# A change to a kernel

A Trainium2 kernel in raw Bass. Each change is traced through the code before it is run; then its result is given, and at the end why.

## The inputs

From the reference program:

~~~python
kernel_name = 'mk_recurrent_d1_jaxref_r8_8e566e'
~~~

The reference program's inputs, by name, type and shape:

~~~text
L0_attn_inputs: float32 [8, 512, 128]
L0_attn_W_qkv: float32 [128, 4096]
L0_attn_W_out: float32 [2048, 128]
L0_ffn_gate_w: float32 [128, 8]
L0_ffn_gate_b: float32 [8]
L0_ffn_w1: float32 [8, 128, 512]
L0_ffn_b1: float32 [8, 512]
L0_ffn_w2: float32 [8, 512, 128]
L0_ffn_b2: float32 [8, 128]
~~~

## The kernel

This version passes the check below. Parts that the changes do not touch are left out, as marked.

~~~python
from contextlib import ExitStack
import numpy as np
import concourse.bass as bass
from concourse import mybir
F32 = mybir.dt.float32
F16 = mybir.dt.float16
U32 = mybir.dt.uint32
BF16 = mybir.dt.bfloat16
ALU = mybir.AluOpType
ACT = mybir.ActivationFunctionType
AX_X = mybir.AxisListType.X
P = 128
NB, SEQ, D = 8, 512, 128
TOK = NB * SEQ
NT = TOK // P
# ... lines 16 to 18 left out
HQ, HKV, DH = 32, 16, 64
# ... lines 20 to 27 left out
SLOTS = 2
GB = SLOTS * NG
BODIES = NB * HKV // SLOTS
HALF = BODIES // 2
# ... lines 32 to 40 left out
UNROLL = 2
G_USERS = [
    [
        [("Q1", 1), ("K0", 2), ("O0", -2)],
        [("V0", 1), ("Q0", 2), ("C0", 1)],
    ],
    [
        [("Q1", 1), ("K0", 2), ("O0", -2)],
        [("V0", 1), ("Q0", 2), ("C0", 1)],
    ],
]
ORDER = [
    {
        "PE": [
            ("S0", 0, 0), ("M1", 1, 3), ("P9", -1, 5), ("S1", 0, 7), ("S2", 0, 11), ("Q1", 1, 14), ("M2", 1, 19),
            ("V0", 1, 20), ("S3", 0, 25), ("S4", 0, 28), ("M3", 1, 32), ("K0", 2, 34), ("S5", 0, 38), ("P0", 0, 41),
            ("P1", 0, 44), ("P2", 0, 47), ("M4", 1, 49), ("S6", 0, 51), ("S7", 0, 55), ("P3", 0, 58), ("P4", 0, 61),
            ("Q0", 2, 63), ("M5", 1, 68), ("S8", 0, 69), ("S9", 0, 72), ("O0", -2, 76), ("C0", 1, 85),
            ("M0", 2, 87), ("P5", 0, 89), ("P6", 0, 92), ("P7", 0, 94), ("P8", 0, 97),
        ],
        "ACT": [
            ("E0", 0, 5), ("E1", 0, 13), ("E2", 0, 17), ("Q1", 1, 22), ("A1", -1, 26), ("E3", 0, 30), ("E4", 0, 34),
            ("V0", 1, 38), ("K0", 2, 41), ("R0", 2, 45), ("E5", 0, 47), ("W0", 1, 51), ("E6", 0, 57), ("E7", 0, 61),
            ("Q0", 2, 70), ("A0", 0, 74), ("E8", 0, 77), ("E9", 0, 81), ("C0", 1, 89), ("C1", 1, 98),
        ],
        "DVE": [
            ("O0", -3, 0), ("B2", 1, 7), ("B3", 1, 12), ("N1", -1, 17), ("B4", 1, 23), ("B5", 1, 26), ("Q1", 1, 28),
            ("A1", -1, 33), ("B6", 1, 37), ("B7", 1, 42), ("V0", 1, 46), ("K0", 2, 50), ("B8", 1, 55),
            ("B9", 1, 60), ("N0", 0, 65), ("B10", 1, 72), ("B11", 1, 74), ("Q0", 2, 77), ("A0", 0, 81),
            ("B0", 2, 91), ("B1", 2, 95),
        ],
        "POOL": [
            ("D0", 0, 1), ("L0", 0, 10), ("D1", 0, 18), ("I0", 1, 24), ("L1", 0, 28), ("L2", 0, 35), ("L3", 0, 42),
            ("L4", 0, 49), ("L5", 0, 57), ("L6", 0, 65), ("L7", 0, 72), ("L8", 0, 82), ("W0", 1, 90),
            ("L9", 0, 94),
        ],
        "SP": [
            ("W0", 1, 4), ("A0", -1, 13), ("Q0", 1, 33), ("K0", 2, 55), ("A1", -1, 64), ("Q1", 1, 78),
# ... lines 79 to 81 left out
    {
        "PE": [
            ("S0", 0, 0), ("P9", -1, 3), ("S1", 0, 5), ("Q1", 1, 9), ("M2", 1, 13), ("S2", 0, 15), ("V0", 1, 18),
            ("S3", 0, 23), ("M3", 1, 26), ("S4", 0, 28), ("K0", 2, 32), ("S5", 0, 36), ("P0", 0, 39), ("P1", 0, 42),
            ("P2", 0, 44), ("P3", 0, 47), ("M4", 1, 49), ("S6", 0, 52), ("S7", 0, 55), ("P4", 0, 59), ("Q0", 2, 61),
            ("M5", 1, 66), ("S8", 0, 67), ("S9", 0, 70), ("O0", -2, 74), ("M0", 2, 83), ("C0", 1, 85),
            ("P5", 0, 87), ("P6", 0, 90), ("P7", 0, 92), ("P8", 0, 95), ("M1", 2, 97),
        ],
        "ACT": [
            ("E0", 0, 5), ("E1", 0, 10), ("Q1", 1, 15), ("E2", 0, 20), ("A1", -1, 25), ("E3", 0, 29), ("F0", 0, 33),
            ("V0", 1, 35), ("K0", 2, 38), ("T0", -3, 38), ("E4", 0, 42), ("F1", 0, 46), ("E5", 0, 48), ("E6", 0, 57), ("E7", 0, 61),
            ("Q0", 2, 67), ("A0", 0, 72), ("E8", 0, 75), ("E9", 0, 79), ("C0", 1, 89), ("C1", 1, 98),
        ],
        "DVE": [
            ("B2", 1, 1), ("B3", 1, 6), ("N1", -1, 11), ("B4", 1, 18), ("B5", 1, 20), ("Q1", 1, 23), ("A1", -1, 30),
            ("B6", 1, 35), ("B7", 1, 39), ("K0", 2, 43), ("V0", 1, 48), ("B8", 1, 54), ("B9", 1, 59), ("N0", 0, 64),
            ("B10", 1, 70), ("B11", 1, 73), ("Q0", 2, 75), ("A0", 0, 80), ("B0", 2, 87), ("B1", 2, 92),
            ("O0", -2, 96),
        ],
        "POOL": [
            ("L0", 0, 10), ("U2", -4, 10), ("L1", 0, 18), ("G0", -1, 25), ("L2", 0, 27), ("U0", -3, 27), ("L3", 0, 34), ("I0", 1, 41),
            ("L4", 0, 47), ("L5", 0, 56), ("U1", -3, 56), ("L6", 0, 63), ("D0", 1, 70), ("L7", 0, 77), ("L8", 0, 84),
            ("L9", 0, 91), ("D1", 1, 98),
        ],
        "SP": [
            ("A0", -1, 2), ("Q0", 1, 33), ("K0", 2, 51), ("A1", -1, 60), ("H0", -4, 60), ("Q1", 1, 76), ("K1", 2, 93),
# ... lines 108 to 110 left out
AHEAD = {"PE": ("K0", "Q0", "Q1", "V0"), "ACT": ("K0", "Q0", "Q1", "V0"), "DVE": ("K0", "Q0", "Q1", "V0"),
         "SP": ("K0", "K1", "Q0", "Q1"), "POOL": ()}
# ... lines 113 to 115 left out
def build(nc, x, w_qkv, w_out, gate_w, gate_b, w1, b1, w2, b2, out):
    slopes = [float(s) for s in alibi_slopes()]
    ctx = ExitStack()
    with ctx:
# ... lines 120 to 160 left out
        top = sb("top", [P, 8, NT], F32)
# ... lines 162 to 173 left out
        row_now = [sb(f"row_now{at}", [P, 2 * D], F16) for at in range(3)]
        xg_more = sb("xg_more", [P, LOAD * BT * 2 * P], F16)
        slot_now = [sb(f"slot_now{at}", [P, 2], U32) for at in range(3)]
# ... lines 177 to 198 left out
        spread = [sb(f"spread{par}", [P, QT, P], F16) for par in range(UNROLL)]
# ... lines 200 to 222 left out
        names = """x0 x1 x2 x3 wq0 wq1 wo sm ident consts small
            stat rstd norm xnD xnA xtr xhi xlo b1tr b1 gate gate_w whi wlo wo_hi wo_lo numbered attz var topexp gap
# ... lines 225 to 238 left out
            for h in range(2):
                s[f"peak{sl}{h}"] = sem(f"s_peak{sl}{h}")
        block = ctx.enter_context(nc.Block())
        def upper(ap):
            return ap.bitcast(BF16).rearrange("p (c two) -> p c two", two=2)[:, :, 1]
        def need(eng, name, value):
            if not (isinstance(value, int) and value <= 0):
                eng.wait_ge(s[name], value)
        def group_done(eng, step, n, u):
            need(eng, f"{step}{u % NG}", n * SLOTS + u // NG + 1)
        def slot_scored(eng, n, sl):
            group_done(eng, "scored", n, sl * NG + NG - 1)
        bodies_of_half = [0, HALF]
        def one_window(engine_name, tasks, w, lo, hi, phase, late=(), part=None):
            table = ORDER[lo // HALF][engine_name]
            for name, off, at in table:
                n = w + off
                if name[0] not in tasks or name == "O0" and n in late or (isinstance(w, int) and not lo <= n < hi):
                    continue
                if isinstance(w, int) and n == lo and name in AHEAD[engine_name]:
                    continue
                if part is not None and FILL_AT.get(name, at) * part[1] // 100 != part[0]:
                    continue
# ... lines 262 to 272 stand in the diff
            bodies_of_half[:] = lo, hi
            for name in AHEAD[engine_name]:
                tasks[name[0]](lo, lo % UNROLL, int(name[1:]))
        def enter_bodies(engine_name, tasks, lo, hi):
            bodies_of_half[:] = lo, hi
            for w in (lo - 2, lo - 1):
                one_window(engine_name, tasks, w, lo, hi, w)
        def run_bodies(eng, engine_name, tasks, lo, hi):
            start, end = lo + (max(TWICE) + UNROLL if lo == 0 else 2 * UNROLL), hi - (2 * UNROLL if lo == 0 else UNROLL)
            for w in range(lo, start):
                one_window(engine_name, tasks, w, lo, hi, w)
            with eng.Fori(start // UNROLL, end // UNROLL) as i_:
                for c in range(UNROLL):
                    one_window(engine_name, tasks, i_ * UNROLL + c, lo, hi, c)
            for w in range(end, hi):
                one_window(engine_name, tasks, w, lo, hi, w)
        def leave_bodies(engine_name, tasks, lo, hi, late=()):
            for w in (hi, hi + 1, hi + 2):
                one_window(engine_name, tasks, w, lo, hi, w, late)
        LATE_O = [w + next(off for name, off, _ in ORDER[0]["PE"] if name == "O0") for w in (HALF, HALF + 1, HALF + 2)]
        LATE_O = [n for n in LATE_O if n < HALF]
        def begin_half(engine_name, tasks, lo, hi, b):
            bodies_of_half[:] = lo, hi
            blocks = (STEPS - FILL_FROM) * STEP * PARTS
            apart = 2
            for i, name in enumerate(AHEAD[engine_name]):
                if apart * i == b:
                    tasks[name[0]](lo, lo % UNROLL, int(name[1:]))
            b -= apart * len(AHEAD["PE"])
            each = (blocks - apart * len(AHEAD["PE"])) // 2
# ... lines 303 to 332 left out
        L, t1, one1, L2, one2, cw = (lg[:, i, :, :] for i in range(6))
        rank_of, total_of = L, t1[:, 0, :]
        def over_e(a):
            return a.unsqueeze(2).to_broadcast([P, NT, E])
        ev = eidx[:, :].unsqueeze(1).to_broadcast([P, NT, E])
        RANK = E * FC
        M_ps, S_ps, O_ps, G_ps = ps[0:2], ps[2:4], ps[4:6], ps[6:8]
        def bank_of(name):
            users_of = G_USERS[bodies_of_half[0] // HALF]
            return next(G_ps[b] for b, users in enumerate(users_of) if name in [user for user, _ in users])
        def bank_free(n, name):
            users = next(users for users in G_USERS[bodies_of_half[0] // HALF] if name in [user for user, _ in users])
            i = [user for user, _ in users].index(name)
            for back in range(1, len(users) + 1):
                user, off = users[i - back]
                body = n + off - users[i][1] - (1 if back > i else 0)
                if isinstance(body, int) and not bodies_of_half[0] <= body < bodies_of_half[1]:
                    continue
                last_reader = {"Q0": "ql0", "Q1": "ql1", "K0": "kl", "V0": "vl", "O0": "acc", "C0": f"crow{SLOTS - 1}"}[user]
                need(nc.tensor, last_reader, body + 1)
                return
        LAST = NT - QT
        def finishes(n):
            return not isinstance(n, int) or n - HALF < LAST
        def pair_of(n, par):
# ... lines 358 to 364 stand in the diff
                return [(n - FIRST_SENT + len(TWICE), par, (n - FIRST_SENT) // UNROLL)]
            if n not in SENDERS:
                return []
            t = n - FIRST_SENT + len([b for b in TWICE if b <= n])
            more = [(t - 1, UNROLL, TWICE.index(n))] if n in TWICE else []
            return more + [(t, n % UNROLL, (n - FIRST_SENT) // UNROLL)]
        def x_bank(q):
            return ps[4] if q == 0 else ps[q % 4]
        def round_of(j):
            sl, j = divmod(j, NR * 2)
            return sl, j // 2, j % 2
        def v_bank():
            return bank_of("V0")[:, :].rearrange("p (t c) -> p t c", t=QT)
        def kv_head(n, sl):
            return bass.ds(pair_index(n) * SLOTS + sl, 1)
        def pair_index(n):
            return n % PAIRS
        sums = outs[:, :].rearrange("p (h x) -> p h x", h=2)[:, :, 0:QT * (DH + 1)]\
            .rearrange("p h (t c) -> p h t c", c=DH + 1)
        def values_of(sl):
            return sums[:, :, :, OUT_COL[sl]:OUT_COL[sl] + DH]
        def by_head(m):
# ... lines 387 to 394 left out
        def _(sp):
# ... lines 396 to 447 left out
            stacks = {"Q": stack_queries, "K": stack_keys, "A": turn_out}
            go_ahead("SP", stacks, 0, HALF)
# ... lines 450 to 455 left out
            enter_bodies("SP", {**stacks, "W": load_weights}, 0, HALF)
            run_bodies(sp, "SP", {**stacks, "W": load_weights}, 0, HALF)
# ... lines 458 to 463 left out
                block_done(sp, "yout", j, c)
                rows = slot_y[bass.ds((j * STEP + c // LOAD * LOAD) * BLK, LOAD * BLK), :]
                k = c % LOAD * BT
                sp.dma_start(rows.rearrange("(q k) d -> q k d", k=LOAD * BT)[:, k:k + BT, :], y_sb[:, c % 2, :, :])                  .then_inc(s[f"ystore{c % 2}"], 16)
            def loads_and_stores(j, c):
                if c % 2 == 1 and (not isinstance(j, int) or j < STEPS - 1):
                    load(j, c // 2 + 2)
                store(j, c - 1)
            for at in range(UNROLL):
                sp.wait_ge(s[f"sent{at}"], len([n for n in SENDERS if n % UNROLL == at]) * 32)
            sp.wait_ge(s[f"sent{UNROLL}"], len(TWICE) * 32)
            load(0, 0)
            leave_bodies("SP", {**stacks, "W": load_weights}, 0, HALF)
            load(0, 1)
            for c in range(1, STEP):
                loads_and_stores(0, c)
            for i_ in range(1, FILL_FROM):
                for c in range(STEP):
                    loads_and_stores(i_, c)
            for j in range(FILL_FROM, STEPS):
                for c in range(STEP):
                    loads_and_stores(j, c)
# ... lines 486 to 492 stand in the diff
                    t, pairs = pair_of(n, par)
                    sp.wait_ge(s["fin"], pairs)
                    sp.nop(nofuse=True)
                    sp.dma_start(ot[:, bass.ds(t, 2), :], X[:, bass.ds(t, 2), :]).then_inc(s["outd"], 16)
# ... lines 497 to 503 stand in the diff
            sp.dma_start(ot[:, LAST:LAST + QT // 2, :], X[:, LAST:LAST + QT // 2, :]).then_inc(s["outd"], 16)
            sp.wait_ge(s["outd"], (LAST // 2 + 2) * 16)
        @block.gpsimd
        def _(pool):
            pool.memset(ident[:, :], 0.0).then_inc(s["small"], 1)
            pool.wait_ge(s["small"], 1)
            pool.affine_select(out=ident[:, :], in_=ident[:, :], compare_op=ALU.not_equal, fill=1.0,
                               base=0, pattern=[[-1, P]], channel_multiplier=1).then_inc(s["ident"], 1)
            pool.iota(kmask[:, :], [[1, SEQ]], base=-(SEQ - P), channel_multiplier=0,
                      allow_small_or_imprecise_dtypes=True).then_inc(s["small"], 1)
            pool.wait_ge(s["small"], 2)
            pool.affine_select(out=kmask[:, :], in_=kmask[:, :], compare_op=ALU.is_ge, fill=-BIG,
                               base=SEQ - P, pattern=[[-1, SEQ]], channel_multiplier=1).then_inc(s["consts"], 1)
            pool.tensor_copy(ident16[:, :], ident[:, :]).then_inc(s["rows"], 1)
            pool.memset(late_k[:, :], HIDE_K).then_inc(s["rows"], 1)
            pool.memset(late_q[:, :], 0.0).then_inc(s["rows"], 1)
            rows = 3
            def row(ins):
                nonlocal rows
                rows += 1
                ins.then_inc(s["rows"], 1)
                pool.wait_ge(s["rows"], rows)
# ... lines 526 to 557 left out
            for par in range(UNROLL):
# ... lines 559 to 576 left out
            def in_between(k):
# ... lines 578 to 590 left out
                name, body = FIRST_ONES["POOL"][k + O_STEPS]
                group_done(pool, "lo", body, int(name[1:]))
                if k == 4:
                    lo = b2_row[32:33, :, :]
                    ins = pool.tensor_tensor(lo, b2v[32:33], lo, ALU.subtract)
                elif k % 2 == 0:
                    ins = pool.tensor_scalar(v, v, WS, 1.0, ALU.mult, ALU.mult)
                else:
                    ins = pool.tensor_copy(b2_row[row:row + 1, :, :], v)
                ins.then_inc(s["small"], 1)
                pool.wait_ge(s["small"], 5 + k)
            def indices(t, at):
                pool.tensor_copy(slot_now[at][:, :].unsqueeze(2), slot_of[:, :, bass.ds(t, 1)]).then_inc(s["ready"], 1)
            def slots(at, k):
                return bass.IndirectOffsetOnAxis(ap=slot_now[at][:, k:k + 1], axis=0)
            def send_ready(n, par, _):
                for t, at, used in sent_with(n, par):
                    if isinstance(t, int) and t == 0:
                        pool.wait_ge(s["routed"], 1)
                        pool.wait_ge(s["zeros"], 16 * ZERO_DMAS)
                    need(pool, f"sent{at}", used * 32)
                    pool.wait_ge(s["rhi"], t + 1)
                    pool.tensor_tensor(row_now[at][:, D:2 * D], mix[:, bass.ds(t, 1), :].rearrange("p a d -> p (a d)"),
# ... lines 614 to 623 stand in the diff
            def fetch_ready(n, par, _):
                t = n - HALF
                need(pool, "added", t - 1)
                indices(t, par)
            def fetch(n, par, k):
                t = n - HALF
                pool.wait_ge(s["ready"], HALF * 2 + t + 1)
                pool.nop(nofuse=True)
                pool.indirect_dma_start(y_now[k][par][:, :], None, slot_y[:, :], slots(par, k)).then_inc(s[f"got{k}{par}"], 16)
            def lo_part(n, _, u):
                group_done(pool, "exp", n, u)
                r = u % NG
                pool.tensor_tensor(t_lo[r], t_p[r], upper(t_p[r]), ALU.subtract).then_inc(s[f"lo{u % NG}"], 1)
            def weights_lo(n, _par, _):
                pool.wait_ge(s["w_hi"], n + 1)
                pool.tensor_tensor(wx_chunk(wx_lo, n), wx_raw[:, :, :].rearrange("p a d -> p (a d)"),
                                   wx_chunk(wx_hi, n), ALU.subtract).then_inc(s["w_lo"], 1)
            LAST_ADDS = (BODIES - 2, BODIES - 1)
            def add_or_leave(n, par, _):
                if not isinstance(n, int) or n not in LAST_ADDS:
                    add_expert(n, par, 0)
            def add_expert(n, par, _):
                t = n - HALF
# ... lines 647 to 650 left out
            sends = {"L": lo_part, "I": send_ready, "D": send, "W": weights_lo}
            enter_bodies("POOL", sends, 0, HALF)
            run_bodies(pool, "POOL", {**sends, "Y": in_between}, 0, HALF)
            leave_bodies("POOL", sends, 0, HALF)
            for k in range(2):
                pool.wait_ge(s[f"ystore{k}"], NBLK // 2 * 16)
            def finish(n, par, k):
# ... lines 658 to 666 left out
                elif k == 1:
# ... lines 668 to 676 left out
            def finish_or_leave(n, par, k):
                if not isinstance(n, int) or (n, k) != (HALF + LAST - 1, 2):
                    finish(n, par, k)
            fetches = {"L": lo_part, "I": fetch_ready, "D": fetch, "G": add_or_leave, "U": finish_or_leave}
            enter_bodies("POOL", fetches, HALF, BODIES)
            run_bodies(pool, "POOL", fetches, HALF, BODIES)
            leave_bodies("POOL", fetches, HALF, BODIES)
            for n in LAST_ADDS:
                add_expert(n, n % UNROLL, 0)
# ... lines 686 to 690 left out
        def _(pe):
# ... lines 692 to 703 left out
            def queries(n, _, sl):
                bank_free(n, f"Q{sl}")
                if isinstance(n, int) and n == 0:
# ... lines 707 to 711 left out
            def keys(n, _par, _):
                bank_free(n, "K0")
                if isinstance(n, int) and n == 0:
# ... lines 715 to 720 left out
            def vals(n, _par, _):
                bank_free(n, "V0")
                if isinstance(n, int) and n == 0:
# ... lines 724 to 731 left out
            def rough(n, par, j):
# ... lines 733 to 740 left out
                if isinstance(n, int) and n == 0 and j == 0:
# ... lines 742 to 749 left out
            def turn_shifts(n, par, _):
                bank_free(n, "C0")
# ... lines 752 to 754 left out
                for i in range(QT):
                    mm = pe.matmul(bank_of("C0")[:, i * P:(i + 1) * P], spread[par][:, i, :], ident16[:, :],
                                   start=True, stop=True)
                mm.then_inc(s["turnc"], 1)
            def scores(n, par, u):
# ... lines 760 to 764 left out
                if isinstance(n, int) and n == 0 and u == 0:
                    pe.wait_ge(s["copied"], 16 * len(COPIES))
                for h, kt, c0 in GROUPS[u % NG]:
                    d = S_ps[u % 2][:, c0:c0 + (QT - kt) * P]
                    at, seen = slice(kt * P, (kt + 1) * P), slice(kt * P, SEQ)
                    k, q = k_st[par][sl], q_st[sl][h]
                    pe.matmul(d, k[:, 0, at], q[:, 0, seen], start=(c0 == 0), stop=False, skip_group_check=True)
                    pe.matmul(d[:, 0:P], k[:, 1, at], q[:, 1, at], start=False, stop=True, skip_group_check=True)
                    if kt < QT - 1:
                        far = slice(0, MARKS)
                        pe.matmul(d[:, P:], k[far, 1, at], q[far, 1, (kt + 1) * P:SEQ], start=False, stop=True,
# ... lines 776 to 780 left out
            def values(n, par, u):
                sl, r = u // NG, u % NG
                if isinstance(n, int) and n == 0:
# ... lines 784 to 805 left out
            def project(n, par, _):
                bank_free(n, "O0")
                if isinstance(n, int) and n == 0:
# ... lines 809 to 839 left out
                pe.matmul(d, xT_hi[:, tok], gw16[:, 1, :], start=False, stop=False)
                pe.matmul(d, xT_lo[:, tok], gw16[:, 1, :], start=False, stop=False)
                mm = pe.matmul(d, xT_lo[:, tok], gw16[:, 0, :], start=False, stop=True)
                if t == NT - 1:
                    mm.then_inc(s["gate"], 1)
            for q in range(1, NB):
                if q > 4:
                    pe.wait_ge(s["xlo"], q - 3)
                turn_inputs(q)
                if q == 4:
                    pe.wait_ge(s["gate_w"], 1)
                if q >= 4:
                    gate_products(q - 4)
            for q in range(NB - 4, NB):
                gate_products(q)
            def ranks(_):
                pe.wait_ge(s["picked"], 1)
                pe.wait_ge(s["b1"], 1)
                rank = ps[4][:, RANK:RANK + (NT + 1) * E]
                pe.matmul(rank, tri[:, :], chosen[:, :, :].rearrange("p t e -> p (t e)"), start=True, stop=False,
                          skip_group_check=True)
                for t in range(NT):
                    mm = pe.matmul(rank[:, (t + 1) * E:].rearrange("p (t e) -> p t e", e=E), ones[:, :],
# ... lines 863 to 870 stand in the diff
            pe.wait_ge(s["w_lo"], HALF)
            def hidden(j, c, e, g):
                if g == 0:
                    need(pe, f"xload{c // LOAD % 2}", (j + c // STEP + 1) * 16)
                block_done(pe, f"gelu{g}", j, c - 1)
                k = c % LOAD * BT
                x_hi, x_lo = (xgT[c // LOAD % 2][:, k:k + BT, part, :] for part in range(2))
                for i in range(FC // PARTS):
                    w = bass.ds(e * FC + g * (FC // PARTS) + i, 1)
                    mm = three(S_ps[g][:, i * BLK:(i + 1) * BLK].rearrange("p (k q) -> p k q", k=BT),
                               wx_hi[:, w, 0, :].rearrange("p a d -> p (a d)"),
                               wx_lo[:, w, 0, :].rearrange("p a d -> p (a d)"), x_hi, x_lo)
                mm.then_inc(s[f"hmm{g}"], 1)
            def down(j, c, e, g):
                y = O_ps[c % 2][:, 0:BT * D]
                if g == 0:
                    block_done(pe, "yout", j, c - 2)
                    pe.matmul(y.rearrange("p (t d) -> p t d", d=D), ones[:, :],
                              b2_row[:, bass.ds(e, 1), :].to_broadcast([P, BT, D]), start=True, stop=False,
                              skip_group_check=True)
                block_done(pe, f"hlo{g}", j, c)
                for f in range(g * (FC // PARTS), (g + 1) * (FC // PARTS)):
                    w = bass.ds(e * FC + f, 1)
# ... lines 894 to 922 left out
            for n in LATE_O[:-1]:
                project(n, n % UNROLL, 0)
            for sl in range(SLOTS):
                pe.wait_ge(s[f"al{sl}"], HALF)
            for c in range(STEP):
                for g in range(PARTS):
                    step_of(0, c, g)
                for n in {2: LATE_O[-1:]}.get(c, ()):
                    project(n, n % UNROLL, 0)
# ... lines 932 to 943 left out
            for j in range(FILL_FROM, STEPS):
                for c in range(STEP):
                    for g in range(PARTS):
                        step_of(j, c, g)
                        begin_half("PE", tasks, HALF, BODIES, fill_part(j, c, g))
# ... lines 949 to 951 left out
            run_bodies(pe, "PE", tasks, HALF, BODIES)
            leave_bodies("PE", tasks, HALF, BODIES)
        @block.scalar
        def _(act):
# ... lines 956 to 982 left out
            def gates(n, par, _):
# ... lines 984 to 993 left out
            def out_hi(n, _, sl):
                if isinstance(n, int) and (n, sl) == (HALF - 1, 1):
                    act.preload_act_table(ACT.Gelu)
                act.wait_ge(s[f"nrm{sl}"], n + 1)
                need(act, f"ta{sl}", n * 16)
                if isinstance(n, int) and (n, sl) == (HALF, 0):
# ... lines 1000 to 1002 left out
            def shifts(n, _, sl):
                act.wait_ge(s["turnc"], n + 1)
                group_done(act, "scored", n - 1, sl * NG + NG - 1)
                for h in range(2):
                    ins = act.copy(q_st[sl][h][DH:DH + 1, 1, :], bank_of("C0")[SHIFT[sl][h]:SHIFT[sl][h] + 1, :])
                ins.then_inc(s[f"crow{sl}"], 1)
            def exponentials(n, _, u):
# ... lines 1010 to 1014 left out
                for h, c0, c1 in parts:
                    e = act.activation(t_p[r][:, c0:c1], S_ps[u % 2][:, c0:c1], ACT.Exp,
                                       scale=slope[:, bass.ds(pair_index(n) * 2 * SLOTS + sl * 2 + h, 1)])
                e.then_inc(s[f"exp{r}"], 1)
            def weigh(n, par, k):
                t = n - HALF
                act.wait_ge(s[f"got{k}{par}"], (t // UNROLL + 1) * 16)
                y = y_now[k][par][:, :]
                to = mix[:, bass.ds(t, 1), :].rearrange("p a d -> p (a d)") if k == 0 else y
                act.activation(to, y, ACT.Copy, scale=top[:, 6 + k, bass.ds(t, 1)]).then_inc(s[f"weighed{k}"], 1)
            def weights_hi(n, _par, _):
# ... lines 1026 to 1029 left out
            def send_hi(n, par, _):
                for t, at, used in sent_with(n, par):
                    need(act, f"sent{at}", used * 32)
                    act.copy(row_now[at][:, 0:D], mix[:, bass.ds(t, 1), :].rearrange("p a d -> p (a d)"))\
# ... lines 1034 to 1038 left out
            turned_hi(0)
            split_hi(Q_PART)
            bodies_of_half[:] = 0, HALF
            act.wait_ge(s["wlo"], V_PART + 1)
            k_hi_part(0, 0, 0)
            act.wait_ge(s["scales"], HQ)
            for sl in range(SLOTS):
                q_hi(0, 0, sl)
            v_hi_part(0, 0, 0)
            roots(1, QT, NT)
            act.preload_act_table(ACT.Exp)
            act.wait_ge(s["norm"], 1)
            norm_odd(1)
            for q in range(1, NB):
                if q + 1 < NB:
                    norm_odd(q + 1)
                turned_hi(q)
            act.wait_ge(s["wo"], 16)
            act.activation(wo_hi[:, :, :].rearrange("p j d -> p (j d)"), wo_in, ACT.Copy, scale=WS)
            act.activation(wo_in, wo_in, ACT.Copy, scale=WS).then_inc(s["wo_hi"], 1)
            act.wait_ge(s["b1tr"], 1)
            act.copy(b1T[:, :], ps[4][:, 0:E * FC]).then_inc(s["b1"], 1)
            def keep_ranks(_):
# ... lines 1062 to 1072 stand in the diff
            def number(b):
                if b % WORD == 0:
                    act.reg_load(word[b // WORD % 2], blk_word[0:1, b // WORD:b // WORD + 1])
                act.reg_alu(expert[b % 2], word[b // WORD % 2], 3 * (b % WORD), ALU.logical_shift_right)
                act.reg_alu(expert[b % 2], expert[b % 2], E - 1, ALU.bitwise_and)
            def gelus(j, c, g):
                e = act.snap(expert[c % 2], min_val=0, max_val=E - 1)
                block_done(act, f"hmm{g}", j, c)
                block_done(act, f"hlo{g}", j, c - 2)
                for i in range(FC // PARTS):
                    f = g * (FC // PARTS) + i
                    ins = act.activation(h32[:, c % 2, f * BLK:(f + 1) * BLK], S_ps[g][:, i * BLK:(i + 1) * BLK],
                                         ACT.Gelu, bias=b1T[:, bass.ds(e * FC + f, 1)], scale=1.0 / WS)
                ins.then_inc(s[f"gelu{g}"], 1)
                if g == 0 and j * STEP + c + 1 < NBLK:
                    number(j * STEP + c + 1)
            def outputs(j, c):
                block_done(act, "ymm", j, c)
                store_done(act, j, c - 2)
                act.copy(y_sb[:, c % 2, :, :].rearrange("p t d -> p (t d)"), O_ps[c % 2][:, 0:BT * D])                   .then_inc(s["yout"], 1)
            act.wait_ge(s["numbered"], 1)
            number(0)
            for c in range(STEP):
                for g in range(PARTS):
                    gelus(0, c, g)
                if c == 1:
                    act.wait_ge(s["ta0"], HALF * 16)
                if c > 0:
                    outputs(0, c - 1)
            for i_ in range(1, FILL_FROM):
                for c in range(STEP):
                    for g in range(PARTS):
                        gelus(i_, c, g)
                    outputs(i_, c - 1)
            for j in range(FILL_FROM, STEPS):
                for c in range(STEP):
                    for g in range(PARTS):
# ... lines 1110 to 1121 stand in the diff
            act.wait_ge(s["tangent"], LAST // 2 + 1)
            act.activation(g_last[:, :], g_last[:, :], ACT.Identity, bias=half[:, 0:1], scale=0.5).then_inc(s["sigmoid"], 1)
            act.wait_ge(s["fin_last"], 2)
            act.dma_start(ot[:, LAST + QT // 2:NT, :], X[:, LAST + QT // 2:NT, :]).then_inc(s["outd"], 16)
        @block.vector
        def _(dve):
            nvec = 0
            def small(ins):
                nonlocal nvec
                nvec += 1
                ins.then_inc(s["stat"], 1)
                dve.wait_ge(s["stat"], nvec)
            for h in range(HQ):
                rows = slice(64 * (h % 2), 64 * (h % 2) + 64)
                dve.memset(qscale[rows, h // 2:h // 2 + 1], DH ** -0.5 / WS / slopes[h]).then_inc(s["scales"], 1)
            def statistics(t0, t1):
                nonlocal nvec
                for t in range(t0, t1):
                    dve.wait_ge(s[f"x{t // 8}"], 16)
                    dve.bn_stats(stats[:, t, :], X[:, t, :]).then_inc(s["stat"], 1)
                    nvec += 1
            def scales_of(k, t0, t1):
                dve.wait_ge(s["stat"], nvec)
# ... lines 1145 to 1161 left out
                                      ALU.subtract, ALU.mult).then_inc(s["xnD"], 1)
            def turned_lo(q):
                dve.wait_ge(s["xhi"], q + 1)
                cols = slice(q * SEQ, (q + 1) * SEQ)
                dve.tensor_tensor(xT_lo[:, cols], x_bank(q), xT_hi[:, cols], ALU.subtract).then_inc(s["xlo"], 1)
            def of_value(src, val):
                small(dve.tensor_reduce(val, src, AX_X, ALU.max))
                small(dve.tensor_tensor(t1, src, over_e(val), ALU.is_lt))
            def of_index(idx):
                small(dve.scalar_tensor_tensor(out=t1, in0=t1, scalar=float(E), in1=ev, op0=ALU.mult, op1=ALU.add))
                small(dve.tensor_reduce(idx, t1, AX_X, ALU.min))
            def choose(k):
                if k == 0:
                    dve.wait_ge(s["consts"], 9)
                    dve.wait_ge(s["gate"], 1)
                    small(dve.scalar_tensor_tensor(out=L, in0=ps[5][:, 0:NT * E].rearrange("p (t e) -> p t e", e=E),
                                                   scalar=1.0 / WS, in1=gb[:, :].unsqueeze(1).to_broadcast([P, NT, E]),
                                                   op0=ALU.mult, op1=ALU.add))
                    small(dve.tensor_reduce(top[:, 0, :], L, AX_X, ALU.max))
                elif k == 1:
                    small(dve.tensor_tensor(t1, L, over_e(top[:, 0, :]), ALU.is_lt))
                    of_index(top[:, 1, :])
# ... lines 1184 to 1192 stand in the diff
            blocks, first, end, first_slot = (per_e[:, i, :] for i in range(4))
            over = scratch[:, 0:TOK // BLK * E].rearrange("p (e j) -> p e j", e=E)
            before = scratch[:, 0:E * E].rearrange("p (e f) -> p e f", e=E)
            ended = scratch[:, :].rearrange("p (b e) -> p b e", e=E)
            def route(k):
                if k == 0:
                    dve.wait_ge(s["kept"], 2)
                    small(dve.tensor_scalar(ecmp[:, :, :], ecmp[:, :, :], 0.0, None, ALU.is_gt))
                    small(dve.tensor_tensor(over, total_of.unsqueeze(2).to_broadcast([P, E, TOK // BLK]), steps[:, :, :],
                                            ALU.is_gt))
                    small(dve.tensor_reduce(blocks, over, AX_X, ALU.add))
                elif k == 1:
                    small(dve.tensor_tensor(before, blocks.unsqueeze(1).to_broadcast([P, E, E]), ecmp[:, :, :], ALU.mult))
                    small(dve.tensor_reduce(first, before, AX_X, ALU.add))
                    small(dve.tensor_tensor(end, first, blocks, ALU.add))
                    small(dve.tensor_scalar(first_slot, first, float(BLK), None, ALU.mult))
                elif k == 2:
                    small(dve.tensor_tensor(cw, rank_of,
                                            first_slot.unsqueeze(1).to_broadcast([P, NT, E]), ALU.add))
                    small(dve.tensor_tensor(t1, cw, one1, ALU.mult))
                    small(dve.tensor_reduce(slot_f[:, 0, :], t1, AX_X, ALU.add))
                elif k == 3:
                    small(dve.tensor_tensor(t1, cw, one2, ALU.mult))
                    small(dve.tensor_reduce(slot_f[:, 1, :], t1, AX_X, ALU.add))
                    small(dve.tensor_copy(slot_of[:, :, :], slot_f[:, :, :]))
                elif k == 4:
                    small(dve.tensor_scalar(slot_bits[:, 0, :, :], slot_of[:, :, :], 7, LOAD * BT - 1, ALU.logical_shift_right,
                                            ALU.bitwise_and))
                elif k == 5:
                    small(dve.tensor_scalar(slot_bits[:, 1, :, :], slot_of[:, :, :], P - 1, 2, ALU.bitwise_and,
                                            ALU.logical_shift_left))
                    small(dve.tensor_scalar(slot_of[:, :, :], slot_of[:, :, :], 9, 9, ALU.logical_shift_right,
                                            ALU.logical_shift_left))
                    small(dve.tensor_tensor(slot_of[:, :, :], slot_of[:, :, :], slot_bits[:, 0, :, :], ALU.bitwise_or))
                    dve.tensor_tensor(slot_of[:, :, :], slot_of[:, :, :], slot_bits[:, 1, :, :], ALU.bitwise_or)\
# ... lines 1228 to 1237 stand in the diff
                    dve.tensor_copy(blk_word[:, :], word_f[:, :]).then_inc(s["numbered"], 1)
                else:
                    dve.wait_ge(s["topexp"], 1)
                    small(dve.tensor_scalar(top[:, 6, :], top[:, 5, :], WS, WS, ALU.mult, ALU.add))
                    small(dve.reciprocal(top[:, 6, :], top[:, 6, :]))
                    small(dve.tensor_tensor(top[:, 7, :], top[:, 6, :], top[:, 5, :], ALU.mult))
            def peaks(n, par, j):
                sl, r, h = round_of(j)
                dve.wait_ge(s[f"rough{sl}"], n * NR + r + 1)
                dve.nop(nofuse=True)
                if j < 2:
                    need(dve, "turnc", n - UNROLL + 1)
                    dve.nop(nofuse=True)
                for i, c0 in ROUNDS[r]:
                    w = (i + 1) * P
                    ins = dve.tensor_tensor_reduce(
                        junk[h][:, c0:c0 + w], M_ps[h][:, c0:c0 + w], kmask[:, SEQ - w:SEQ], -1.0 / 1024, 3e38,
                        ALU.add, ALU.min, spread[par][:, i, SHIFT[sl][h]:SHIFT[sl][h] + 1])
                ins.then_inc(s[f"peak{sl}{h}"], 1)
            def q_lo(n, _, sl):
                dve.wait_ge(s[f"qh{sl}"], n + 1)
                dve.scalar_tensor_tensor(
# ... lines 1260 to 1319 left out
            enter_bodies("DVE", {**tasks, "Y": choose}, 0, HALF)
            dve.wait_ge(s["zeros"], 16 * ZERO_DMAS)
            run_bodies(dve, "DVE", {**tasks, "Y": lambda k: route(k - CHOICES)}, 0, HALF)
            leave_bodies("DVE", {**tasks, "Y": lambda k: route(k - CHOICES)}, 0, HALF, late=LATE_O)
# ... lines 1324 to 1330 left out
            for c in range(STEP):
                for g in range(PARTS):
                    parts(0, c, g)
                for n in {1: LATE_O[:-1], 3: LATE_O[-1:]}.get(c, ()):
                    accumulate(n, n % UNROLL, 0)
# ... lines 1336 to 1339 left out
            for j in range(FILL_FROM, STEPS):
                for c in range(STEP):
                    for g in range(PARTS):
                        parts(j, c, g)
                        begin_half("DVE", tasks, HALF, BODIES, fill_part(j, c - 1, g))
            for g in range(PARTS):
                begin_half("DVE", tasks, HALF, BODIES, fill_part(STEPS - 1, STEP - 1, g))
            run_bodies(dve, "DVE", tasks, HALF, BODIES)
            leave_bodies("DVE", tasks, HALF, BODIES, late=[BODIES - 1])
            dve.wait_ge(s["gated"], LAST // 2 + 1)
            dve.wait_ge(s["acc"], BODIES - 1)
# ... lines 1351 to 1356 left out
            dve.wait_ge(s["op"], BODIES)
# ... lines 1358 to 1365 left out
def kernel(**inputs):
# ... lines 1367 to 1372 left out
    for name in _INS:
        a = _np.ascontiguousarray(inputs[name])
        arrays[f"in_{name}"] = a
        args.append(nc.dram_tensor(f"in_{name}", a.shape, _mybir.dt.from_np(a.dtype), kind="ExternalInput").ap())
# ... lines 1377 to 1380 left out
~~~

## The check

Each version is built for the chip and then run in the instruction-level simulator with its race detector on. The run must end, and the outputs must be finite and agree with the reference within bounds. A version can fail by a data race, a semaphore race, a deadlock, NaN or inf, wrong values, a read of memory that it has not written, or a refusal by the build. The simulator fills memory that was never written with NaN and refuses most reads of bytes that still belong to an earlier tile.

## Change 1, to the kernel above

~~~diff
--- before.py
+++ after.py
@@ -262,11 +262,13 @@
                 tasks[name[0]](n, (phase + off) % UNROLL, int(name[1:]))
                 if "Y" in tasks and isinstance(n, int) and (name, n) in FIRST_ONES[engine_name]:
                     tasks["Y"](FIRST_ONES[engine_name].index((name, n)))
-        FIRST_ONES = {"DVE": [("B1", 0), ("B5", 0), ("B9", 0), ("Q0", 1), ("B9", 1), ("B11", 1), ("B5", 2), ("B9", 2), ("B5", 3), ("B9", 3),
-                              ("B5", 5), ("B9", 5), ("B5", 6), ("A1", HALF - 1)],
-                      "PE": [("S2", 0)], "ACT": [("E3", 0)],
-                      "POOL": [("L3", 0), ("L7", 0), ("L1", 1), ("L5", 1), ("L9", 1), ("L3", 2), ("L7", 2), ("L3", 3), ("L7", 3)]}
-        CHOICES = 4
+        FIRST_ONES = {"SP": [("A1", HALF), ("A1", HALF + 1), ("A0", HALF + 2), ("A1", HALF + 2)],
+                      "DVE": [("B1", 0), ("B3", 0), ("B5", 0), ("B7", 0), ("B9", 0), ("B11", 0),
+                              ("B3", 1), ("B5", 1), ("B7", 1), ("B9", 1), ("N0", 0), ("B11", 1),
+                              ("N0", 5), ("N0", 8), ("A1", HALF - 1)],
+                      "PE": [("C0", 0)], "ACT": [("C1", 0), ("C1", HALF + 1)],
+                      "POOL": [("L1", 0), ("L3", 0), ("L5", 0), ("L7", 0), ("L9", 0), ("L1", 1), ("L4", 1), ("L6", 1), ("L9", 1)]}
+        CHOICES = 6
         FILL_AT = {"M0": 84, "B0": 85, "B1": 85, "M1": 95, "M2": 18, "B4": 18, "B5": 18, "M3": 35, "B6": 35, "B7": 35, "M4": 51,
                    "B8": 51, "B9": 51, "M5": 68, "B10": 68, "B11": 68}
         def go_ahead(engine_name, tasks, lo, hi):
@@ -358,7 +360,7 @@
             return n - HALF - par, (n - HALF) // UNROLL + 1
         def tiles_of(m, t, k=2):
             return m[:, bass.ds(t, k), :].rearrange("p t d -> p (t d)")
-        FIRST_SENT, TWICE = 4, (6, 9, 12, 15, 18)
+        FIRST_SENT, TWICE = 2, (4, 7, 10)
         SENDERS = range(FIRST_SENT, FIRST_SENT + NT - len(TWICE))
         def sent_with(n, par):
             if not isinstance(n, int):
@@ -486,7 +488,7 @@
                     for g in range(PARTS):
                         begin_half("SP", stacks, HALF, BODIES, fill_part(j, c, g))
             store(STEPS - 1, STEP - 1)
-            for c in range(4):
+            def inputs_again(c):
                 sp.dma_start(X[:, 8 * c:8 * c + 8, :], xt[:, 8 * c:8 * c + 8, :]).then_inc(s["xend"], 16)
             def hand_out(n, par, _):
                 if par == 1 and finishes(n):
@@ -497,7 +499,7 @@
             def hand_out_or_leave(n, par, _):
                 if not isinstance(n, int) or n != HALF + LAST - 1:
                     hand_out(n, par, 0)
-            run_bodies(sp, "SP", {**stacks, "H": hand_out_or_leave}, HALF, BODIES)
+            run_bodies(sp, "SP", {**stacks, "H": hand_out_or_leave, "Y": inputs_again}, HALF, BODIES)
             leave_bodies("SP", stacks, HALF, BODIES)
             hand_out(HALF + LAST - 1, 1, 0)
             sp.wait_ge(s["fin_last"], 1)
@@ -614,10 +616,7 @@
                                        row_now[at][:, 0:D], ALU.subtract).then_inc(s["ready"], 1)
                     indices(t, at)
             def send(n, par, k):
-                sent = [(t, at) for t, at, _ in sent_with(n, par) if (k, at) != (1, UNROLL)]
-                if k == 1 and isinstance(n, int) and n - 1 in TWICE:
-                    sent.append(sent_with(n - 1, 0)[0][:2])
-                for t, at in sent:
+                for t, at, _ in sent_with(n, par):
                     pool.wait_ge(s["ready"], t * 2 + 2)
                     pool.nop(nofuse=True)
                     pool.indirect_dma_start(slot_x[:, :], slots(at, k), row_now[at][:, :], None).then_inc(s[f"sent{at}"], 16)
@@ -863,8 +862,8 @@
                                    chosen[:, t, :].unsqueeze(1).to_broadcast([P, NT - t, E]),
                                    start=False, stop=(t == NT - 1), skip_group_check=True)
                 mm.then_inc(s["ranked"], 1)
-            enter_bodies("PE", tasks, 0, HALF)
-            run_bodies(pe, "PE", {**tasks, "Y": ranks}, 0, HALF)
+            enter_bodies("PE", {**tasks, "Y": ranks}, 0, HALF)
+            run_bodies(pe, "PE", tasks, 0, HALF)
             leave_bodies("PE", tasks, 0, HALF, late=LATE_O)
             for u in range(GB):
                 group_done(pe, "exp", HALF - 1, u)
@@ -1062,11 +1061,11 @@
                 act.wait_ge(s["ranked"], 1)
                 act.copy(rank_of, ps[4][:, RANK:RANK + NT * E].rearrange("p (t e) -> p t e", e=E)).then_inc(s["kept"], 1)
                 act.copy(total_of, ps[4][:, RANK + NT * E:RANK + (NT + 1) * E]).then_inc(s["kept"], 1)
-                act.wait_ge(s["gap"], 1)
-                act.activation(top[:, 5, :], top[:, 4, :], ACT.Exp).then_inc(s["topexp"], 1)
-            enter_bodies("ACT", {**tasks, "W": weights_hi}, 0, HALF)
+            enter_bodies("ACT", {**tasks, "W": weights_hi, "Y": keep_ranks}, 0, HALF)
+            act.wait_ge(s["gap"], 1)
+            act.activation(top[:, 5, :], top[:, 4, :], ACT.Exp).then_inc(s["topexp"], 1)
             act.wait_ge(s["consts"], 9)
-            run_bodies(act, "ACT", {**tasks, "W": weights_hi, "R": send_hi, "Y": keep_ranks}, 0, HALF)
+            run_bodies(act, "ACT", {**tasks, "W": weights_hi, "R": send_hi}, 0, HALF)
             leave_bodies("ACT", {**tasks, "W": weights_hi, "R": send_hi}, 0, HALF)
             word = [act.alloc_register(f"act_word{k}") for k in range(2)]
             expert = [act.alloc_register(f"act_expert{k}") for k in range(2)]
@@ -1110,12 +1109,18 @@
                         gelus(j, c, g)
                         begin_half("ACT", tasks, HALF, BODIES, fill_part(j, c - 1, g))
                     outputs(j, c - 1)
+            act.preload_act_table(ACT.Exp)
             begin_half("ACT", tasks, HALF, BODIES, fill_part(STEPS - 1, STEP - 1, 0))
             outputs(STEPS - 1, STEP - 1)
             for g in range(1, PARTS):
                 begin_half("ACT", tasks, HALF, BODIES, fill_part(STEPS - 1, STEP - 1, g))
-            act.preload_act_table(ACT.Exp)
-            run_bodies(act, "ACT", {**tasks, "F": weigh, "T": gates}, HALF, BODIES)
+            def weigh_first(_):
+                for k in range(2):
+                    weigh(HALF, HALF % UNROLL, k)
+            def weigh_other(n, par, k):
+                if not isinstance(n, int) or n != HALF:
+                    weigh(n, par, k)
+            run_bodies(act, "ACT", {**tasks, "F": weigh_other, "T": gates, "Y": weigh_first}, HALF, BODIES)
             leave_bodies("ACT", {**tasks, "F": weigh}, HALF, BODIES)
             act.wait_ge(s["added"], NT)
             act.activation(g_last[:, :], tiles_of(mix, LAST, QT), ACT.Tanh, scale=0.5).then_inc(s["tangent"], 1)
@@ -1184,9 +1189,11 @@
                 elif k == 2:
                     small(dve.tensor_tensor(one1, ev, over_e(top[:, 1, :]), ALU.is_equal))
                     small(dve.scalar_tensor_tensor(out=L2, in0=one1, scalar=-3e38, in1=L, op0=ALU.mult, op1=ALU.add))
+                elif k == 3:
+                    of_value(L2, top[:, 2, :])
+                elif k == 4:
+                    of_index(top[:, 3, :])
                 else:
-                    of_value(L2, top[:, 2, :])
-                    of_index(top[:, 3, :])
                     small(dve.tensor_tensor(one2, ev, over_e(top[:, 3, :]), ALU.is_equal))
                     dve.tensor_tensor(chosen[:, 0:NT, :], one1, one2, ALU.add).then_inc(s["picked"], 1)
                     dve.tensor_tensor(top[:, 4, :], top[:, 2, :], top[:, 0, :], ALU.subtract).then_inc(s["gap"], 1)
@@ -1228,10 +1235,9 @@
                        .then_inc(s["routed"], 1)
                 elif k == 6:
                     small(dve.tensor_tensor(ended, block_no[:, :, :], end.unsqueeze(1).to_broadcast([P, NBLK, E]), ALU.is_ge))
-                elif k == 7:
                     small(dve.tensor_reduce(blk_f[:, :], ended, AX_X, ALU.add))
                     small(dve.tensor_scalar(blk_f[:, :], blk_f[:, :], E - 1.0, None, ALU.min))
-                elif k == 8:
+                elif k == 7:
                     small(dve.tensor_tensor(eights[:, :, :], eights[:, :, :],
                                             blk_f[0:1, :].rearrange("p (a b) -> p a b", b=WORD), ALU.mult))
                     small(dve.tensor_reduce(word_f[:, :], eights[:, :, :], AX_X, ALU.add))
~~~

### Trace

1. Hunks in order.
- FIRST_ONES, CHOICES 4 to 6: re-times side work on DVE, PE, ACT, POOL; adds an SP list.
- FIRST_SENT 4 to 2, TWICE to (4, 7, 10): tile/body map, `row_now`, `slot_now`, `sent0..2`, and the loop start in run_bodies.
- SP: four `X` reloads (`xend`) move into A0/A1 of bodies 32 to 34.
- `send`: both scatters of a doubled body's extra tile now go in that body.
- PE `ranks` moves into enter_bodies (`ps[4]`).
- ACT `keep_ranks` moves into enter_bodies; the topexp work goes after it.
- ACT: Exp preload earlier; weigh of body 32 moves to C1 of body 33.
- DVE choose is split into 0..5; route steps 6 and 7 merge.

2. DVE indices. BODIES = 8·16/2 = 64, HALF = 32. Window -2 runs B1 of body 0: choose(0). Window -1 runs B3, B5, B7, B9, B11 of body 0: choose(1..5). All lie in enter_bodies, where "Y" is choose. Window 0: B3, B5, B7, B9 of body 1 give route(0..3); N0 of body 0 (at 65) gives route(4), and B11 of body 1 (at 74) gives route(5). Table order agrees with list order. N0 of 5 gives route(6), N0 of 8 route(7), A1 of 31 in window 32 (leave_bodies) index 14, route(8), the `else`. No step is skipped or doubled, provided windows 5 and 8 are Python integers.

3. Are they? `start` = 0 + 10 + 2 = 12, `end` = 28. Windows 0..11 are integers, so yes; the Fori runs 12..27. POOL's last entry (L9, 1) is window 1.

4. Split choose: does t1 survive from choose(3) to choose(4)? of_value ends in `small`, which waits. Between them DVE issues B8 and B9 of body 0 and K0; the printed peaks write junk and spread, not `lg`. ACT's write to `total_of` (t1) follows `ranked`, which follows `picked`, incremented in choose(5) after every earlier `small` wait. DVE next uses t1 in route(2), behind `dve.wait_ge(s["kept"], 2)`. Ordered both ways.

5. ranks after C0 of body 0, window -1. It waits `picked` and `b1`. Can that cycle? DVE reaches choose(5) after B11 of body 0, needing M5 of body 0, which PE issues at 68, before C0 at 85. DVE's K0 of body 1 needs PE's K0 at 34, also earlier. DVE's Q0 comes after B11. `b1` is incremented by ACT before its enter_bodies. No cycle.

6. Bank ps[4]. ranks writes columns from RANK with start=True; the earlier b1 transpose there was read by ACT's copy behind `b1`, and x_bank(0) was read by DVE before choose. In windows -2 and -1 PE touches M_ps (0, 1) and G_ps (6, 7); O_ps[0] is first written by P0 of body 0 in window 0. The wait of P0 stands in left-out lines, but keep_ranks now runs sooner than before relative to P0, so that side only loosens. `tri` and `ones` have writers left out; the chain runs through `dve.wait_ge(s["consts"], 9)` to `picked`. Whether that count covers `tri` is not printed.

7. ACT. C1 of body 0 at window -1 is index 0 and calls keep_ranks, after C1 itself, which waits turnc ≥ 1 and scored of body -1 (value 0, skipped). `ranked` arrives from PE by step 5. Then `gap`, from choose(5), and Exp into top[:,5]. route(8) waits topexp far later. Exp was preloaded before enter_bodies, so the table is right.

8. Senders. range(2, 31). Body 2: t=0; 3: 1; 4: tiles 2 and 3; 5: 4; 6: 5; 7: 6 and 7; 8: 8; 9: 9; 10: 10 and 11; 11: 12; 30: 28+3 = 31. All 32 tiles, once each. Symbolic n = 13: 13-2+3 = 14, and integer 12 gives 13: continuous. The largest symbolic n is 27+2 = 29 (R0), within range. `used` for body 12: (12-2)//2 = 5, and 2, 4, 6, 8, 10 are five earlier even senders. At the end SP waits 15·32, 14·32 and 3·32; 15+14+3 = 32.

9. Is FIRST_SENT = 2 too early? R0 has offset 2, and "R" exists only from run_bodies: body 2 lands in window 0, the first chance. I0 of body 2 lands in window 1, after DVE's route(5) in window 0. It waits `routed`, `zeros`, and `rhi` ≥ 1. N0 of body 0, before route(4), depends on POOL's lo parts in window 0, where I0 of body 1 returns []. No cycle.

10. send. For body 4, D0 issues tiles 2 and 3 with column 0, D1 with column 1. `ready` ≥ 6 and 8 are reached by I0 in window 3. Each tile adds 32 to its own `sent`. Row buffer 2 is rewritten by R0 of body 7 in window 5, behind sent2 ≥ 32, after D1 of window 4. Even buffer: R0 of body 6 at window 4 waits 64, from bodies 2 and 4; D1 of body 4 sits at POOL 18 and needs only E0, issued earlier on ACT. Full multiples of all outstanding scatters are awaited, as the Trainium skill's DMA page requires. `ready` still ends at 64, which fetch expects.

11. POOL in_between. Nine entries as before, in order L1, L3, L5, L7, L9 (body 0), L1, L4, L6, L9 (body 1). Its wait on `lo` names a group POOL has itself already issued, so it is satisfiable. O_STEPS is left out; the list length is unchanged.

12. inputs_again. A1 of 32 is window 33, A1 of 33 window 34, A0 and A1 of 34 window 35; `start` for the second half is 36, so all are integers. Four calls, c = 0..3, xend 64 as before. The consumer is in left-out finish lines; U0 of body 32 is POOL window 35, after L2. Could SP's A1 of 34 wait on POOL past U0? Before it SP runs A0 of 34, Q0 of 36, K0 of 37. PE's K0 (at 32) precedes P3, which needs L3, the first POOL item behind U0. ACT's K0 (38) and DVE's K0 (43) follow E3 and B7, which need no L3. P9 of 34 needs L9 of 34, from window 34. A K stack for slot 0 would await S4 of 35, at PE 28. SP's K1, which would need S9, comes after A1. So a full 64 at U0 would still be met. X's earlier readers only get longer to finish.

13. weigh_first. C1 of 33 is window 32, index 1, in run_bodies. Order of `weighed`: t=0 at the end of window 32, t=1 at F0 of window 33. POOL's G0 of body 32 is window 33. got00 and got10 come from D0 and D1 of body 32 in POOL window 31 (enter_bodies), which need nothing from this ACT window. y_now[k][0] is refilled by body 34's fetch only after `added` ≥ 1, which follows G0 of 32 at 25, before I0 at 41. Safe.

14. The Exp preload now precedes the last `outputs` and begin_half; all gelus have been issued by the end of the loop, and Copy is in every set by the Trainium skill's ScalarE page.

15. Weighing. No printed line yields a fault. Counts, indices and the route/choose numbering agree. The riskiest new access is ranks' write of ps[4] during window -1 with its reads of `tri`; `picked` behind consts 9, and `b1`, close what is printed. Next is xend at U0, closed by the order in step 12. The forecast is a pass, with residual doubt in left-out initialisers and waits.

Verdict before the run: it passes the check (chance of passing: 80 in 100).

### Result

The version passed the check. It also gave the right result on a Trainium2 chip.

## Why change 1 passed

A near version deadlocked:

~~~text
DeadlockException: Deadlock detected!
simulate(): machine quiescent with 5 timeline(s) still parked — deadlock:
  The program has branches, so an instruction said to be still to come may never run.
  Core 0: PL is stuck at I-2491 (EventSemaphore, just before kernel.py:675): s_xend (Sem152) is 48 and must be >= 64. Everything found on this core that adds to it has run; SP I-1175 (DMACopy, kernel.py:492) is the last in program order.
[cut]
~~~

From that version to this one:

~~~diff
--- before.py
+++ after.py
@@ -263,5 +263,5 @@
                 if "Y" in tasks and isinstance(n, int) and (name, n) in FIRST_ONES[engine_name]:
                     tasks["Y"](FIRST_ONES[engine_name].index((name, n)))
-        FIRST_ONES = {"SP": [("A1", HALF + c) for c in range(4)],
+        FIRST_ONES = {"SP": [("A1", HALF), ("A1", HALF + 1), ("A0", HALF + 2), ("A1", HALF + 2)],
                       "DVE": [("B1", 0), ("B3", 0), ("B5", 0), ("B7", 0), ("B9", 0), ("B11", 0),
                               ("B3", 1), ("B5", 1), ("B7", 1), ("B9", 1), ("N0", 0), ("B11", 1),
~~~

The easiest break is the moved reload of `X`: four `inputs_again` calls must run for `xend` to reach 4·16 = 64. `one_window` calls "Y" only when `isinstance(n, int) and (name, n) in FIRST_ONES[engine_name]`. In the second half `start` is 32 + 2·2 = 36, so windows 32 to 35 are unrolled with Python integers, and from window 36 the Fori makes the body symbolic.

SP's A0 and A1 have offset -1. The near version listed `[("A1", HALF + c) for c in range(4)]`, bodies 32 to 35, hence windows 33, 34, 35 and 36. The fourth lies in the Fori, where no body is an int, so its DMA was never emitted. Three reloads add 48, and the message says just that: `s_xend` "is 48 and must be >= 64", everything that adds to it has run, and the last is an SP DMACopy. POOL stays parked; the others are likely held behind it.

Here `("A0", HALF + 2), ("A1", HALF + 2)` puts the third and fourth calls both in window 35. The deciding rule comes from the code; the message confirms the count. The POOL wait stands in left-out lines and is known from the message.

The trace in hindsight. Step 12 decided it: it put the four entries in windows 33, 34, 35 and 35 against a `start` of 36, the count that the near version misses. One detail is false: step 4 says that DVE next uses t1 in route(2), but route(0) already reads it as `total_of`. That read stands behind the same wait on `kept`, so the order holds. Recounted: the DVE list gives choose 0 to 5 and route 0 to 8; the senders cover tiles 0 to 31 with 15, 14 and 3 tiles per buffer.

Step 15 ranked `ps[4]` above `xend`, while the near version broke on `xend`. Steps 6 (writer of `tri`, the wait of P0), 11 (O_STEPS) and 12 (the POOL wait) rested partly on left-out lines. The message puts that wait just before line 675, past `elif k == 1:` in `finish`, so it likely belongs to a later step than the U0 named in steps 12 and 15; U0 was the stricter case. The pass settles those doubts for the simulator; the chip run shows a right result.

To carry over. When side work is hung on named steps and called only for integer bodies, subtract each step's offset from its body and check that the window falls outside the Fori range, then count the calls against the semaphore value awaited.
